# A change to a kernel

A Trainium2 kernel in raw Bass. Each change is traced through the code before it is run; then its result is given, and at the end why.

## The inputs

From the reference program:

~~~python
kernel_name = 'mk_vit_tower_cls_d1_tok_img1024_r4_055836'
~~~

The reference program's inputs, by name, type and shape:

~~~text
x: float32 [32, 3, 96, 96]
cls_tok: float32 [1, 1, 256]
L0_tok_cls_token: float32 [1, 1, 256]
L0_tok_cls_pos_embedding: float32 [1, 1, 256]
L0_tok_ln1_g: float32 [768]
L0_tok_ln1_b: float32 [768]
L0_tok_W: float32 [768, 256]
L0_tok_bias: float32 [256]
L0_tok_ln2_g: float32 [256]
L0_tok_ln2_b: float32 [256]
L0_attn_wq: float32 [256, 256]
L0_attn_bq: float32 [256]
L0_attn_wk: float32 [256, 256]
L0_attn_bk: float32 [256]
L0_attn_wv: float32 [256, 256]
L0_attn_bv: float32 [256]
L0_attn_wo: float32 [256, 256]
L0_attn_bo: float32 [256]
L0_attn_wfq: float32 [256, 256]
L0_attn_bfq: float32 [256]
L0_attn_wfg: float32 [256, 256]
L0_attn_bfg: float32 [256]
L0_attn_up: float32 [16, 1, 16]
L0_attn_uz: float32 [16, 1, 16]
L0_ffn_gate_w: float32 [256, 8]
L0_ffn_gate_b: float32 [8]
L0_ffn_expert_w: float32 [8, 256, 512]
L0_ffn_expert_b: float32 [8, 512]
L0_ffn_out_w: float32 [512, 256]
L0_ffn_out_b: float32 [256]
~~~

## The kernel

This version passes the check below. Parts that the changes do not touch are left out, as marked.

~~~python
import numpy as np
import concourse.bass as bass
from concourse import mybir
from concourse.alu_op_type import AluOpType as ALU
from contextlib import ExitStack
F32 = mybir.dt.float32
F32R = mybir.dt.float32r
U32 = mybir.dt.uint32
ACT = mybir.ActivationFunctionType
AX = mybir.AxisListType
BATCH, CH, IMG, PATCH = 32, 3, 96, 16
GRID = IMG // PATCH
DIM = 256
PDIM = CH * PATCH * PATCH
KC = DIM // 128
PC = PDIM // 128
SEQ = GRID * GRID + 2
HEADS, HD = 16, 16
HH = HEADS // 2
EXPERTS, HID = 8, 512
HC = HID // 128
IMGS = 3
TOK = IMGS * SEQ
TILES = -(-BATCH // IMGS)
EPS = 1e-5
PAIR = 2 * SEQ
HALF = HH * SEQ
ROOT2 = float(np.sqrt(2.0))
C_ID, C_PE, C_J, C_MASK, C_IOTA, C_SEL = 0, 128, 384, 992, 993, 1001
C_END = C_SEL + TOK
L_G1, L_B1, L_BQ, L_BK, L_BFQ, L_BFG, L_BV = 0, 6, 12, 14, 16, 18, 20
L_UPZ, L_GATE, L_EB = 22, 86, 102
L_END = L_EB + HC * EXPERTS
R_BIAS, R_G2, R_BO, R_OB, R_GB = 0, 256, 512, 768, 1024
R_END = 1032
def vit_tower(nc, x, w_patch, w_attn, w_exp, w_out, consts, cols, rows, heads4, out):
    es = ExitStack()
    with es:
        def sb(name, shape, dt=F32):
            return es.enter_context(nc.sbuf_tensor(name, shape, dt))
        def sem(name):
            return es.enter_context(nc.semaphore(name))
        cst = sb("cst", [128, C_END])
        col = sb("col", [128, L_END])
        row = sb("row", [TOK, R_END])
# ... lines 46 to 50 left out
        wa_hi = sb("wa_hi", [128, 6, KC, DIM], F32R)
        wa_lo = sb("wa_lo", [128, 6, KC, DIM], F32R)
        WQ, WK, WV, WFQ, WO, WFG = range(6)
# ... lines 54 to 57 left out
        fold_hi = sb("fold_hi", [128, EXPERTS, KC, DIM], F32R)
        fold_lo = sb("fold_lo", [128, EXPERTS, KC, DIM], F32R)
        fold_bias = sb("fold_bias", [EXPERTS, DIM])
        jmat = sb("jmat", [4 * HEADS, HEADS * SEQ], F32R)
        bias1 = sb("bias1", [TOK, DIM])
        extra = sb("extra", [TOK, DIM])
        bias_o = sb("bias_o", [TOK, DIM])
# ... lines 65 to 80 left out
        gamma2 = sb("gamma2", [TOK, DIM])
# ... lines 82 to 84 left out
        st3 = sb("st3", [TOK, 6])
        mv3 = sb("mv3", [TOK, 2])
        ve3 = sb("ve3", [TOK, 1])
        rs3 = sb("rs3", [TOK, 1])
        hn = sb("hn", [TOK, DIM])
        hT_hi = sb("hT_hi", [128, KC, TOK], F32R)
        hT_lo = sb("hT_lo", [128, KC, TOK], F32R)
        q = sb("q", [128, KC, TOK])
        q_hi = sb("q_hi", [128, KC, IMGS, TOK], F32R)
        q_lo = sb("q_lo", [128, KC, IMGS, TOK], F32R)
        k = sb("k", [128, KC, TOK])
        k_s = sb("k_s", [128, 2, KC, TOK], F32R)
        k_bd = sb("k_bd", [128, 2 * KC, HH, TOK], F32R)
        v_s = sb("v_s", [TOK, 2, HH, 2, HD])
        v_bd = sb("v_bd", [PAIR, IMGS, DIM])
        gsum = sb("gsum", [128, KC, IMGS])
        glo_hi = sb("glo_hi", [128, KC, IMGS], F32R)
        glo_lo = sb("glo_lo", [128, KC, IMGS], F32R)
        cth = sb("cth", [128, KC, TOK])
        epz = sb("epz", [TOK, 2 * HEADS])
        epz1 = sb("epz1", [TOK, HEADS])
        rp = sb("rp", [TOK, HEADS])
        sp = sb("sp", [TOK, 2 * HEADS])
        sp4 = sb("sp4", [TOK, 4 * HEADS], F32R)
        spT = sb("spT", [4 * HEADS, TOK], F32R)
        sq = sb("sq", [TOK, HEADS, SEQ])
# ... lines 111 to 125 left out
        un = sb("un", [TOK, DIM])
        uT_hi = sb("uT_hi", [128, KC, TOK], F32R)
        uT_lo = sb("uT_lo", [128, KC, TOK], F32R)
        logit = sb("logit", [TOK, EXPERTS])
        top = sb("top", [TOK, 8])
        topi = sb("topi", [TOK, 8], U32)
        topf = sb("topf", [TOK, 1])
        hot = sb("hot", [TOK, EXPERTS])
        hotT = sb("hotT", [EXPERTS, TOK])
        acc = sb("acc", [TOK, 2, DIM])
        biases = sb("biases", [TOK, DIM])
        res = sb("res", [TOK, DIM])
        bank = [es.enter_context(nc.psum_tensor(f"bank{i}", [128, 512], F32)) for i in range(8)]
        ident = cst[:, C_ID:C_ID + 128]
        idtok = cst[0:TOK, C_ID:C_ID + TOK]
# ... lines 141 to 146 left out
        ebT = col[:, L_EB:L_EB + HC * EXPERTS].rearrange("p (k n) -> p k n", k=HC)
        done = {name: sem("s_" + name) for name in """ld_cst ld_col ld_row ld_head4 ld_wp ld_wa ld_wout
            zeros nhalf bias_cols wp_hi wp_lo wa_hi wa_lo gate_hi gate_lo jmat
            mm_bias1 mm_bias_o mm_extra mm_fb bias1 bias_o extra gamma2 fold_bias
            mm_fold fold_hi fold_lo
            ld_x st1 mv1 ve1 rs1 xn mm_xT xT_hi xT_lo mm_y y st2 mv2 ve2 rs2 yg h h_res
            st3 mv3 ve3 rs3 hn mm_hT hT_hi hT_lo mm_q q q_hi q_lo mm_k k k_hi k_lo k_bd
            mm_v v_s v_bd gsum glo_hi glo_lo mm_c cth mm_pz epz epz1 rp sps spn sp_hi sp_lo mm_spT spT
            mm_g mm_s sq sc smax sd ex ssum rsum pr mm_pT pT mm_ctx ctx_hi ctx_lo mm_o h2
            st4 mv4 ve4 rs4 un mm_uT uT_hi uT_lo mm_lg logit top topi topf hot mm_f acc
            mm_hotT hotT mm_fbias biases res stored""".split()}
        ld_wexp = [sem(f"s_ld_wexp{n}") for n in range(2)]
        block = es.enter_context(nc.Block())
        def free(eng, semaphore, n):
            if not (isinstance(n, int) and n <= 0):
                eng.wait_ge(semaphore, n)
        def flat(t):
            return t.rearrange("p c t -> p (c t)")
        def diag(t, j):
            base = t[:, j, 0, 0:SEQ]
            return bass.AP(base.tensor, base.offset, [base.ap[0], [TOK + SEQ, IMGS], [1, SEQ]])
        def images(t, j):
            return t[:, j, :].rearrange("p (g t) -> p g t", g=IMGS)
        def wait_apart(eng, semaphore, n, settled):
            if not isinstance(n, int):
                eng.wait_ge(settled, 1)
            eng.wait_ge(semaphore, n)
        def has_next(i):
            return not (isinstance(i, int) and i >= TILES - 1)
        def run(eng, iteration):
            iteration(0, True, False, False)
            iteration(1, True, True, False)
            iteration(2, True, True, True)
            with eng.Fori(3, TILES - 2) as i:
                iteration(i, True, True, True)
            iteration(TILES - 2, True, True, True)
            iteration(TILES - 1, True, True, True)
            iteration(TILES, False, True, True)
            iteration(TILES + 1, False, False, True)
        @block.sync
        def _(sync):
            sync.dma_start(xt[:], x[0:TOK, :]).then_inc(done["ld_x"], 16)
            sync.dma_start(wp[:], w_patch).then_inc(done["ld_wp"], 16)
            sync.wait_ge(done["xn"], 1)
            sync.dma_start(xt[:], x[TOK:2 * TOK, :]).then_inc(done["ld_x"], 16)
            sync.dma_start(wa[:], w_attn).then_inc(done["ld_wa"], 16)
            def load_experts(n):
                if n >= 2:
                    sync.wait_ge(done["mm_fold"], 2 * n - 2)
                at = 2 * (n % 2)
                sync.dma_start(wexp[:, :, at:at + 2, :], w_exp[:, :, 2 * n:2 * n + 2, :]).then_inc(ld_wexp[n % 2], 16)
            load_experts(0)
            load_experts(1)
            def iteration(i, a, b, c):
                if a:
                    if isinstance(i, int) and i == 0:
                        load_experts(2)
                        load_experts(3)
                    if isinstance(i, int) and i == 0:
                        sync.wait_ge(done["zeros"], 4)
                    sync.wait_ge(done["k_lo"], i + 1)
                    free(sync, done["smax"], i)
                    for hd in range(HH):
                        part = slice(hd * HD, (hd + 1) * HD)
                        sync.dma_start(
                            k_bd[part, :, hd, :].bitcast(F32),
                            k_s[part].rearrange("p a k t -> p (a k) t").bitcast(F32)).then_inc(done["k_bd"], 16)
                    if not (isinstance(i, int) and i >= TILES - 2):
                        patches = x[bass.ds((i + 2) * TOK, TOK), :]
                        sync.wait_ge(done["xn"], i + 2)
                        sync.dma_start(xt[:], patches).then_inc(done["ld_x"], 16)
                    free(sync, done["mm_ctx"], i)
                    sync.wait_ge(done["v_s"], i + 1)
                    for g in range(IMGS):
                        for par in range(2):
                            sync.dma_start(v_bd[par * SEQ:(par + 1) * SEQ, g, :],
                                           v_s[g * SEQ:(g + 1) * SEQ, par].rearrange("p a b d -> p (a b d)"))\
                                .then_inc(done["v_bd"], 16)
                if c:
                    sync.wait_ge(done["res"], i - 1)
                    sync.dma_start(out[bass.ds((i - 2) * TOK, TOK), :], res[:]).then_inc(done["stored"], 16)
            run(sync, iteration)
            sync.wait_ge(done["stored"], 16 * TILES)
        @block.gpsimd
        def _(pool):
            pool.dma_start(cst[:], consts).then_inc(done["ld_cst"], 16)
            pool.memset(nhalf[:], -0.5).then_inc(done["nhalf"], 1)
            pool.memset(q_hi[:].bitcast(F32), 0.0).then_inc(done["zeros"], 1)
            pool.memset(q_lo[:].bitcast(F32), 0.0).then_inc(done["zeros"], 1)
            pool.memset(v_s[:], 0.0).then_inc(done["zeros"], 1)
            pool.memset(k_bd[:].bitcast(F32), 0.0).then_inc(done["zeros"], 1)
            pool.wait_ge(done["nhalf"], 1)
            def rstd(out_ap, in_ap, ready, result, n):
                pool.wait_ge(ready, n)
                pool.tensor_tensor(out_ap, in_ap, nhalf[:], ALU.pow).then_inc(result, 1)
            rstd(rs1[:], ve1[:], done["ve1"], done["rs1"], 1)
            def iteration(i, a, b, c):
                if a:
                    rstd(rs2[:], ve2[:], done["ve2"], done["rs2"], i + 1)
                    rstd(rs3[:], ve3[:], done["ve3"], done["rs3"], i + 1)
                if b:
                    pool.wait_ge(done["smax"], i)
                    pool.tensor_tensor(sd[:], sc[:], smax[:].unsqueeze(2).to_broadcast([TOK, HEADS, SEQ]),
                                       ALU.subtract).then_inc(done["sd"], 1)
                if b:
                    pool.wait_ge(done["rsum"], i)
                    free(pool, done["mm_pT"], 2 * (i - 1))
                    pool.tensor_tensor(pr[:], ex[:], rsum[:].unsqueeze(2).to_broadcast([TOK, HEADS, SEQ]),
                                       ALU.mult).then_inc(done["pr"], 1)
                if a:
                    pool.wait_ge(done["q_hi"], i + 1)
                    for j in range(KC):
                        pool.tensor_tensor(diag(q_lo, j), images(q, j), diag(q_hi, j).bitcast(F32),
                                           ALU.subtract).then_inc(done["q_lo"], 1)
                    if has_next(i):
                        rstd(rs1[:], ve1[:], done["ve1"], done["rs1"], i + 2)
                if b:
                    rstd(rs4[:], ve4[:], done["ve4"], done["rs4"], i)
                if a:
                    if isinstance(i, int) and i == 0:
                        pool.wait_ge(done["bias_o"], 1)
                    pool.wait_ge(done["h"], i + 1)
                    free(pool, done["h2"], i)
                    pool.tensor_tensor(h_res[:], h[:], bias_o[:], ALU.add).then_inc(done["h_res"], 1)
            run(pool, iteration)
        @block.scalar
        def _(act):
            act.dma_start(col[:], cols).then_inc(done["ld_col"], 16)
# ... lines 275 to 288 left out
            def fold_hi_part(e0, e1):
                for e in range(e0, e1):
                    act.wait_ge(done["mm_fold"], e + 1)
                    act.copy(fold_hi[:, e].rearrange("p k d -> p (k d)"), bank[2 + e % 2][:, :]).then_inc(done["fold_hi"], 1)
            def patches_hi(n, tile):
                act.wait_ge(done["mm_xT"], 2 * tile + n + 1)
                if n == 0:
                    free(act, done["mm_y"], tile)
                act.copy(flat(xT_hi[:, 3 * n:3 * n + 3, :]), bank[n][:, 0:3 * TOK]).then_inc(done["xT_hi"], 1)
            def iteration(i, a, b, c):
                first = isinstance(i, int) and i == 0
                def exponentials():
                    act.wait_ge(done["sd"], i)
                    free(act, done["pr"], i - 1)
                    act.activation(ex[:], sd[:], ACT.Exp).then_inc(done["ex"], 1)
# ... lines 304 to 332 left out
                    free(act, done["mm_fbias"], i - 2)
                    act.copy(hotT[:], bank[7][0:EXPERTS, 0:TOK]).then_inc(done["hotT"], 1)
                if a:
                    act.wait_ge(done["mm_q"], i + 1)
                    if first:
                        act.wait_ge(done["bias_cols"], 2)
                        act.wait_ge(done["zeros"], 4)
                    for m in range(KC):
                        ins = act.activation(q[:, m, :], bank[0][:, m * TOK:(m + 1) * TOK], ACT.Identity,
                                             bias=col[:, L_BQ + m:L_BQ + m + 1])
                    ins.then_inc(done["q"], 1)
                    act.wait_ge(done["q"], i + 1)
                    for m in range(KC):
                        ins = act.copy(diag(q_hi, m), images(q, m))
                    ins.then_inc(done["q_hi"], 1)
                if c:
                    act.wait_ge(done["mm_fbias"], i - 1)
                    free(act, done["res"], i - 2)
                    act.copy(biases[:], bank[6][0:TOK, 0:DIM]).then_inc(done["biases"], 1)
                if a:
                    act.wait_ge(done["mm_k"], i + 1)
                    for m in range(KC):
                        ins = act.activation(k[:, m, :], bank[1][:, m * TOK:(m + 1) * TOK], ACT.Identity,
                                             bias=bk4[:, m:m + 1], scale=0.25)
                    ins.then_inc(done["k"], 1)
                    act.wait_ge(done["k"], i + 1)
                    free(act, done["k_bd"], 16 * HH * i)
                    act.copy(k_s[:, 0], k[:]).then_inc(done["k_hi"], 1)
                    act.wait_ge(done["mm_v"], i + 1)
                    free(act, done["v_bd"], 6 * 16 * i)
                    pv = bank[0][0:TOK, 0:DIM].rearrange("p (a b d) -> p a b d", a=HH, b=2)
                    for par in range(2):
                        ins = act.copy(v_s[:, par, :, par, :], pv[:, :, par, :])
                    ins.then_inc(done["v_s"], 1)
                if b:
                    for n in range(2):
                        act.wait_ge(done["mm_pT"], 2 * (i - 1) + n + 1)
                        if n == 0:
                            free(act, done["mm_ctx"], i - 1)
                        act.copy(flat(pT[:, n * HH // 2:(n + 1) * HH // 2, :]), bank[6 + n][0:PAIR, 0:HH // 2 * TOK])\
                            .then_inc(done["pT"], 1)
                if a:
                    act.wait_ge(done["mm_c"], i + 1)
                    for m in range(KC):
                        ins = act.activation(cth[:, m, :], bank[1][:, m * TOK:(m + 1) * TOK], ACT.Tanh, bias=bf[:, m:m + 1])
                    ins.then_inc(done["cth"], 1)
                if b:
# ... lines 380 to 390 left out
        def _(pe):
            def mm3(o, left, right):
                last = len(left) - 1
                for n, ((lh, ll), (rh, rl)) in enumerate(zip(left, right)):
                    pe.matmul(o, lh, rh, start=(n == 0), stop=False)
                    pe.matmul(o, lh, rl, start=False, stop=False)
                    ins = pe.matmul(o, ll, rh, start=False, stop=(n == last))
                return ins
# ... lines 399 to 417 left out
            def fold(e0, e1):
                for e in range(e0, e1):
                    pe.wait_ge(ld_wexp[e // 2 % 2], 16 * (e // 4 + 1))
                    if e >= 2:
                        pe.wait_ge(done["fold_lo"], e - 1)
                    for m in range(KC):
                        for j in range(HC):
                            ins = pe.matmul(bank[2 + e % 2][:, m * DIM:(m + 1) * DIM],
                                            wexp[:, j, e % 4, m * 128:(m + 1) * 128], wout[:, j, :],
                                            start=(j == 0), stop=(j == HC - 1))
                    ins.then_inc(done["mm_fold"], 1)
            def transpose_patches(n, tile):
                pe.wait_ge(done["xn"], tile + 1)
                for j in range(3):
                    ins = pe.transpose(bank[n][:, j * TOK:(j + 1) * TOK],
                                       xn[:, (3 * n + j) * 128:(3 * n + j + 1) * 128], idtok)
                ins.then_inc(done["mm_xT"], 1)
            def iteration(i, a, b, c):
                first = isinstance(i, int) and i == 0
                hT = [(hT_hi[:, j, :], hT_lo[:, j, :]) for j in range(KC)]
                uT = [(uT_hi[:, j, :], uT_lo[:, j, :]) for j in range(KC)]
                def weights(which, m):
                    return [tuple(w[:, which, j, m * 128:(m + 1) * 128] for w in (wa_hi, wa_lo)) for j in range(KC)]
                def project(bk, which, result):
                    for m in range(KC):
                        ins = mm3(bank[bk][:, m * TOK:(m + 1) * TOK], weights(which, m), hT)
                    ins.then_inc(result, 1)
                def experts(n):
                    for e in (2 * n, 2 * n + 1):
                        ins = mm3(bank[2 + n % 2][0:TOK, (e % 2) * DIM:(e % 2 + 1) * DIM], uT,
                                  [(fold_hi[:, e, j, :], fold_lo[:, e, j, :]) for j in range(KC)])
                    ins.then_inc(done["mm_f"], 1)
# ... lines 450 to 462 left out
                    pe.transpose(bank[7][0:4 * HEADS, 0:TOK], sp4[:].bitcast(F32), idtok).then_inc(done["mm_spT"], 1)
                if c:
                    pe.wait_ge(done["un"], i - 1)
                    for j in range(KC):
                        ins = pe.transpose(bank[2][:, j * TOK:(j + 1) * TOK], un[:, j * 128:(j + 1) * 128], idtok)
                    ins.then_inc(done["mm_uT"], 1)
                if b:
                    pe.wait_ge(done["spT"], i)
                    for n in range(2):
                        pe.matmul(bank[6 + n][0:TOK, 0:HALF], spT[:], jmat[:, n * HALF:(n + 1) * HALF],
                                  start=True, stop=True).then_inc(done["mm_g"], 1)
                    pe.wait_ge(done["k_bd"], 16 * HH * i)
                    free(pe, done["h2"], i - 1)
                    for n in range(2):
                        o = bank[4 + n][0:TOK, 0:HALF].rearrange("p (a b) -> p a b", a=HH)
                        keys = [tuple(k_bd[:, KC * w + n, :, g * SEQ:(g + 1) * SEQ] for w in range(2))
                                for g in range(IMGS)]
                        mm3(o, [(q_hi[:, n, g, :], q_lo[:, n, g, :]) for g in range(IMGS)],
                            keys).then_inc(done["mm_s"], 1)
                if c:
                    pe.wait_ge(done["uT_lo"], i - 1)
                    free(pe, done["acc"], EXPERTS * (i - 2))
                    if isinstance(i, int) and i == 2:
                        pe.wait_ge(done["fold_lo"], EXPERTS)
                    mm3(bank[3][0:TOK, 0:EXPERTS], uT,
                        [(gate_hi[:, j, :], gate_lo[:, j, :]) for j in range(KC)]).then_inc(done["mm_lg"], 1)
                    experts(0)
                if isinstance(i, int) and i < 2:
                    fold(4 * i, 4 * i + 4)
                if a:
                    pe.wait_ge(done["hn"], i + 1)
                    for j in range(KC):
                        ins = pe.transpose(bank[0][:, j * TOK:(j + 1) * TOK], hn[:, j * 128:(j + 1) * 128], idtok)
                    ins.then_inc(done["mm_hT"], 1)
                if c:
                    pe.wait_ge(done["logit"], i - 1)
                    experts(1)
                    pe.wait_ge(done["hot"], i - 1)
                    pe.transpose(bank[7][0:EXPERTS, 0:TOK], hot[:], idtok).then_inc(done["mm_hotT"], 1)
                if a:
                    if first:
                        pe.wait_ge(done["wa_lo"], 6)
                    pe.wait_ge(done["hT_lo"], i + 1)
                    project(0, WQ, done["mm_q"])
                if c:
                    pe.wait_ge(done["hotT"], i - 1)
                    pe.matmul(bank[6][0:TOK, 0:DIM], hotT[:], fold_bias[:], start=True, stop=True)\
                        .then_inc(done["mm_fbias"], 1)
                if a:
                    project(1, WK, done["mm_k"])
                    pe.wait_ge(done["q"], i + 1)
                    mm3(bank[0][0:TOK, 0:DIM], hT, [(wa_hi[:, WV, j, :], wa_lo[:, WV, j, :]) for j in range(KC)])\
                        .then_inc(done["mm_v"], 1)
                if b:
                    if c:
                        pe.wait_ge(done["biases"], i - 1)
                    pe.wait_ge(done["pr"], i)
# ... lines 520 to 522 left out
                            ins = pe.transpose(bank[6 + n][0:PAIR, j * TOK:(j + 1) * TOK], pair, idtok)
                        ins.then_inc(done["mm_pT"], 1)
                if a:
                    pe.wait_ge(done["k"], i + 1)
                    pe.wait_ge(done["q_lo"], KC * (i + 1))
                    pe.wait_ge(done["glo_lo"], i + 1)
                    both = [tuple(diag(t, j) for t in (q_hi, q_lo)) for j in range(KC)] + \
                        [tuple(t[:, j, :].unsqueeze(2).to_broadcast([128, IMGS, SEQ]) for t in (glo_hi, glo_lo))
                         for j in range(KC)]
                    for m in range(KC):
                        o = bank[1][:, m * TOK:(m + 1) * TOK].rearrange("p (g t) -> p g t", g=IMGS)
                        ins = mm3(o, weights(WFQ, m) + weights(WFG, m), both)
                    ins.then_inc(done["mm_c"], 1)
                if b:
                    pe.wait_ge(done["pT"], 2 * i)
                    pe.wait_ge(done["v_bd"], 6 * 16 * i)
# ... lines 539 to 544 left out
                                            pT[:, j, g * SEQ:(g + 1) * SEQ], start=True, stop=True)
                    ins.then_inc(done["mm_ctx"], 1)
                if a:
                    if has_next(i):
                        pe.wait_ge(done["v_s"], i + 1)
                        transpose_patches(0, i + 1)
                    pe.wait_ge(done["cth"], i + 1)
                    for j in range(KC):
# ... lines 553 to 570 left out
        def _(dve):
            def stats(in_ap, st, s_st, mv, s_mv, ve, s_ve, n):
                dve.bn_stats(st, in_ap).then_inc(s_st, 1)
                wait_apart(dve, s_st, n, done["ve1"])
                dve.bn_aggr(mv[:], st).then_inc(s_mv, 1)
                dve.wait_ge(s_mv, n)
                dve.tensor_scalar(ve[:], mv[:, 1:2], EPS, None, ALU.add).then_inc(s_ve, 1)
            def normalise(o, in_ap, mv, rs, s_rs, n, result):
                dve.wait_ge(s_rs, n)
                dve.tensor_scalar(o, in_ap, mv[:, 0:1], rs[:], ALU.subtract, ALU.mult).then_inc(result, 1)
            def ln1(n):
                dve.wait_ge(done["ld_x"], 16 * n)
                for c in range(2):
                    ins = dve.bn_stats(st1[:, c, :], xt[:, c * 384:(c + 1) * 384])
                ins.then_inc(done["st1"], 1)
                wait_apart(dve, done["st1"], n, done["ve1"])
                dve.bn_aggr(mv1[:], st1[:].rearrange("p a b -> p (a b)")).then_inc(done["mv1"], 1)
                dve.wait_ge(done["mv1"], n)
                dve.tensor_scalar(ve1[:], mv1[:, 1:2], EPS, None, ALU.add).then_inc(done["ve1"], 1)
# ... lines 590 to 605 left out
            dve.tensor_tensor(extra[:], bank[6][0:TOK, 0:DIM], pe_pos, ALU.add).then_inc(done["extra"], 1)
            dve.tensor_scalar(gamma2[:], row[:, R_G2:R_G2 + DIM], patch_mask, None, ALU.mult).then_inc(done["gamma2"], 1)
# ... lines 608 to 618 left out
                dve.wait_ge(done["mm_fb"], 1)
                dve.tensor_tensor(fold_bias[:], bank[7][0:EXPERTS, 0:DIM], row[0:EXPERTS, R_OB:R_OB + DIM], ALU.add)\
                    .then_inc(done["fold_bias"], 1)
            def fold_lo_part(e0, e1):
                for e in range(e0, e1):
                    dve.wait_ge(done["fold_hi"], e + 1)
                    o, hi = (t[:, e].rearrange("p k d -> p (k d)") for t in (fold_lo, fold_hi))
                    dve.tensor_tensor(o, bank[2 + e % 2][:, :], hi.bitcast(F32), ALU.subtract).then_inc(done["fold_lo"], 1)
            def split_lo(t_lo, t_hi, psum, s_hi, n, result):
                dve.wait_ge(s_hi, n)
                dve.tensor_tensor(t_lo, psum, t_hi.bitcast(F32), ALU.subtract).then_inc(result, 1)
            def patches_lo(n, tile):
                split_lo(flat(xT_lo[:, 3 * n:3 * n + 3, :]), flat(xT_hi[:, 3 * n:3 * n + 3, :]),
                         bank[n][:, 0:3 * TOK], done["xT_hi"], 2 * tile + n + 1, done["xT_lo"])
            def iteration(i, a, b, c):
                first = isinstance(i, int) and i == 0
                def experts(n):
                    dve.wait_ge(done["mm_f"], 4 * (i - 2) + n + 1)
                    for e in (2 * n, 2 * n + 1):
                        psum = bank[2 + n % 2][0:TOK, (e % 2) * DIM:(e % 2 + 1) * DIM]
                        which = 1 if e in (3, 5, 7) else 0
                        before = acc[:, which, :]
                        if e == 0:
                            before = h2[:]
                        elif e == 3:
                            dve.wait_ge(done["biases"], i - 1)
                            before = biases[:]
                        else:
                            dve.wait_ge(done["acc"], EXPERTS * (i - 2) + (e if e <= 2 else e - 1))
                        dve.scalar_tensor_tensor(acc[:, which, :], psum, hot[:, e:e + 1], before,
                                                 ALU.mult, ALU.add).then_inc(done["acc"], 1)
                def scores(n):
                    dve.wait_ge(done["mm_s"], 2 * (i - 1) + n + 1)
                    dve.wait_ge(done["sq"], 2 * (i - 1) + n + 1)
                    dve.tensor_tensor(flat(sc[:, n * HH:(n + 1) * HH, :]), bank[4 + n][0:TOK, 0:HALF],
                                      flat(sq[:, n * HH:(n + 1) * HH, :]), ALU.subtract).then_inc(done["sc"], 1)
# ... lines 655 to 688 left out
                    fold_lo_part(4 * i, 4 * i + 4)
                if c:
                    dve.wait_ge(done["mm_lg"], i - 1)
                    dve.tensor_tensor(logit[:], bank[3][0:TOK, 0:EXPERTS], row[:, R_GB:R_GB + EXPERTS], ALU.add)\
                        .then_inc(done["logit"], 1)
                    wait_apart(dve, done["logit"], i - 1, done["ve1"])
                    dve.max(top[:], logit[:]).then_inc(done["top"], 1)
# ... lines 696 to 717 left out
                if c:
                    experts(1)
                if a:
                    dve.wait_ge(done["gsum"], i + 1)
                    dve.tensor_scalar(glo_hi[:], gsum[:], 1.0 / SEQ, None, ALU.mult).then_inc(done["glo_hi"], 1)
                    dve.wait_ge(done["glo_hi"], i + 1)
                    dve.scalar_tensor_tensor(glo_lo[:], gsum[:], 1.0 / SEQ, glo_hi[:].bitcast(F32),
                                             ALU.mult, ALU.subtract).then_inc(done["glo_lo"], 1)
                    dve.wait_ge(done["k_hi"], i + 1)
                    dve.tensor_tensor(k_s[:, 1], k[:], k_s[:, 0].bitcast(F32), ALU.subtract).then_inc(done["k_lo"], 1)
# ... lines 728 to 743 left out
                    dve.tensor_scalar(epz1[:], epz[:, HEADS:2 * HEADS], 1.0, None, ALU.add).then_inc(done["epz1"], 1)
                    dve.tensor_scalar(sp[:, 0:HEADS], epz[:, 0:HEADS], 1.0, ROOT2 / SEQ, ALU.add, ALU.mult)\
                        .then_inc(done["sps"], 1)
                if b:
                    dve.wait_ge(done["h2"], i)
                    stats(h2[:], st4[:], done["st4"], mv4, done["mv4"], ve4, done["ve4"], i)
                if a:
# ... lines 751 to 753 left out
                    dve.wait_ge(done["rp"], i + 1)
                    dve.scalar_tensor_tensor(sp[:, HEADS:2 * HEADS], sp[:, 0:HEADS], -float(SEQ), rp[:],
                                             ALU.mult, ALU.mult).then_inc(done["spn"], 1)
                if a and has_next(i):
                    patches_lo(1, i + 1)
                if a:
                    dve.wait_ge(done["spn"], i + 1)
                    dve.tensor_copy(sp4[:, 0:2 * HEADS], sp[:]).then_inc(done["sp_hi"], 1)
# ... lines 762 to 765 left out
                    normalise(un[:], h2[:], mv4, rs4, done["rs4"], i, done["un"])
                if c:
                    experts(3)
                    dve.wait_ge(done["acc"], EXPERTS * (i - 1))
                    free(dve, done["stored"], 16 * (i - 2))
                    dve.tensor_tensor(res[:], acc[:, 0, :], acc[:, 1, :], ALU.add).then_inc(done["res"], 1)
            run(dve, iteration)
def _constants():
    c = np.zeros((128, C_END), np.float32)
    c[:, C_ID:C_ID + 128] = np.eye(128)
    omega = np.arange(DIM // 4, dtype=np.float32) / np.float32(DIM // 4 - 1)
    omega = (np.float32(1.0) / np.float32(10000.0) ** omega).astype(np.float32)
    yy, xx = np.meshgrid(np.arange(GRID), np.arange(GRID), indexing="ij")
    yo = yy.reshape(-1)[:, None].astype(np.float32) * omega[None]
    xo = xx.reshape(-1)[:, None].astype(np.float32) * omega[None]
    pe = np.concatenate((np.sin(xo), np.cos(xo), np.sin(yo), np.cos(yo)), axis=1)
    for g in range(IMGS):
        c[g * SEQ + 2:(g + 1) * SEQ, C_PE:C_PE + DIM] = pe
        c[g * SEQ + 2:(g + 1) * SEQ, C_MASK] = 1.0
        c[0, C_SEL + g * SEQ + 2:C_SEL + (g + 1) * SEQ] = 1.0
        c[1, C_SEL + g * SEQ] = 1.0
        c[2:4, C_SEL + g * SEQ + 1] = 1.0
    for hd in range(HEADS):
        at = slice(C_J + hd * SEQ, C_J + (hd + 1) * SEQ)
        for part in range(2):
            c[2 * HEADS * part + hd, at] = np.arange(SEQ)
            c[2 * HEADS * part + HEADS + hd, at] = 1.0
    c[:, C_IOTA:C_IOTA + EXPERTS] = np.arange(EXPERTS)
    return c
def kernel(**inputs):
# ... lines 796 to 802 left out
    def chunks(w):
        return w.reshape(-1, 128, *w.shape[1:]).swapaxes(0, 1)
    def patch_order(w):
        return w.reshape(PATCH * PATCH, CH, *w.shape[1:]).swapaxes(0, 1).reshape(PDIM, *w.shape[1:])
# ... lines 807 to 831 left out
    args = [nc.dram_tensor(k, v.shape, F32, kind="ExternalInput").ap() for k, v in arrays.items()]
    args.append(nc.dram_tensor("out", (TILES * TOK, DIM), F32, kind="ExternalOutput").ap())
# ... lines 834 to 837 left out
~~~

## The check

Each version is built for the chip and then run in the instruction-level simulator with its race detector on. The run must end, and the outputs must be finite and agree with the reference within bounds. A version can fail by a data race, a semaphore race, a deadlock, NaN or inf, wrong values, a read of memory that it has not written, or a refusal by the build. The simulator fills memory that was never written with NaN and refuses most reads of bytes that still belong to an earlier tile. The race detector takes semaphore waits and drains, with what follows from them, as order. Queue order serves between TensorE's matmuls and transposes, except in the row-tile case below; on another engine it does not order a compute instruction's write after an earlier compute instruction's read, whatever the distance. It also counts as data races, when nothing orders them, two engines on one PSUM bank and 32-partition quadrant, reads included; two matmuls from different row tiles of one tiling mode into one bank and quadrant; and two Pool instructions in which different Q7 cores both read or both write the same 16 partitions, the cores being counted from each operand's start partition. A wait on an engine's compute instruction covers its earlier compute instructions. Most reads of SBUF or PSUM bytes last written under another tensor's name are refused, padding included.

## Change 1, to the kernel above

~~~diff
--- before.py
+++ after.py
@@ -58,6 +58,8 @@
         fold_hi = sb("fold_hi", [128, EXPERTS, KC, DIM], F32R)
         fold_lo = sb("fold_lo", [128, EXPERTS, KC, DIM], F32R)
         fold_bias = sb("fold_bias", [EXPERTS, DIM])
+        fbias_hi = sb("fbias_hi", [EXPERTS, DIM], F32R)
+        fbias_lo = sb("fbias_lo", [EXPERTS, DIM], F32R)
         jmat = sb("jmat", [4 * HEADS, HEADS * SEQ], F32R)
         bias1 = sb("bias1", [TOK, DIM])
         extra = sb("extra", [TOK, DIM])
@@ -89,17 +91,20 @@
         hn = sb("hn", [TOK, DIM])
         hT_hi = sb("hT_hi", [128, KC, TOK], F32R)
         hT_lo = sb("hT_lo", [128, KC, TOK], F32R)
+        qk = sb("qk", [TOK, 2, DIM])
         q = sb("q", [128, KC, TOK])
-        q_hi = sb("q_hi", [128, KC, IMGS, TOK], F32R)
-        q_lo = sb("q_lo", [128, KC, IMGS, TOK], F32R)
+        q_hi = sb("q_hi", [128, KC, TOK], F32R)
+        q_lo = sb("q_lo", [128, KC, TOK], F32R)
+        q_bd = sb("q_bd", [128, 2 * KC, IMGS, TOK], F32R)
         k = sb("k", [128, KC, TOK])
         k_s = sb("k_s", [128, 2, KC, TOK], F32R)
         k_bd = sb("k_bd", [128, 2 * KC, HH, TOK], F32R)
         v_s = sb("v_s", [TOK, 2, HH, 2, HD])
         v_bd = sb("v_bd", [PAIR, IMGS, DIM])
         gsum = sb("gsum", [128, KC, IMGS])
-        glo_hi = sb("glo_hi", [128, KC, IMGS], F32R)
-        glo_lo = sb("glo_lo", [128, KC, IMGS], F32R)
+        glo_hi = sb("glo_hi", [128, KC, IMGS, SEQ], F32R)
+        glo_lo = sb("glo_lo", [128, KC, IMGS, SEQ], F32R)
+        craw = sb("craw", [TOK, DIM])
         cth = sb("cth", [128, KC, TOK])
         epz = sb("epz", [TOK, 2 * HEADS])
         epz1 = sb("epz1", [TOK, HEADS])
@@ -131,7 +136,7 @@
         topi = sb("topi", [TOK, 8], U32)
         topf = sb("topf", [TOK, 1])
         hot = sb("hot", [TOK, EXPERTS])
-        hotT = sb("hotT", [EXPERTS, TOK])
+        hotT = sb("hotT", [EXPERTS, TOK], F32R)
         acc = sb("acc", [TOK, 2, DIM])
         biases = sb("biases", [TOK, DIM])
         res = sb("res", [TOK, DIM])
@@ -147,11 +152,11 @@
         ebT = col[:, L_EB:L_EB + HC * EXPERTS].rearrange("p (k n) -> p k n", k=HC)
         done = {name: sem("s_" + name) for name in """ld_cst ld_col ld_row ld_head4 ld_wp ld_wa ld_wout
             zeros nhalf bias_cols wp_hi wp_lo wa_hi wa_lo gate_hi gate_lo jmat
-            mm_bias1 mm_bias_o mm_extra mm_fb bias1 bias_o extra gamma2 fold_bias
+            mm_bias1 mm_bias_o mm_extra mm_fb bias1 bias_o extra gamma2 fold_bias fbias_hi fbias_lo
             mm_fold fold_hi fold_lo
             ld_x st1 mv1 ve1 rs1 xn mm_xT xT_hi xT_lo mm_y y st2 mv2 ve2 rs2 yg h h_res
-            st3 mv3 ve3 rs3 hn mm_hT hT_hi hT_lo mm_q q q_hi q_lo mm_k k k_hi k_lo k_bd
-            mm_v v_s v_bd gsum glo_hi glo_lo mm_c cth mm_pz epz epz1 rp sps spn sp_hi sp_lo mm_spT spT
+            st3 mv3 ve3 rs3 hn mm_hT hT_hi hT_lo mm_qk qt kt q q_hi q_lo q_bd mm_k k k_hi k_lo k_bd
+            mm_v v_s v_bd gsum glo_hi glo_lo mm_c craw mm_cT cth mm_pz epz epz1 rp sps spn sp_hi sp_lo mm_spT spT
             mm_g mm_s sq sc smax sd ex ssum rsum pr mm_pT pT mm_ctx ctx_hi ctx_lo mm_o h2
             st4 mv4 ve4 rs4 un mm_uT uT_hi uT_lo mm_lg logit top topi topf hot mm_f acc
             mm_hotT hotT mm_fbias biases res stored""".split()}
@@ -167,6 +172,8 @@
             return bass.AP(base.tensor, base.offset, [base.ap[0], [TOK + SEQ, IMGS], [1, SEQ]])
         def images(t, j):
             return t[:, j, :].rearrange("p (g t) -> p g t", g=IMGS)
+        def means():
+            return gsum[:].rearrange("p k g -> p (k g)").unsqueeze(2).to_broadcast([128, KC * IMGS, SEQ])
         def wait_apart(eng, semaphore, n, settled):
             if not isinstance(n, int):
                 eng.wait_ge(settled, 1)
@@ -203,7 +210,7 @@
                         load_experts(2)
                         load_experts(3)
                     if isinstance(i, int) and i == 0:
-                        sync.wait_ge(done["zeros"], 4)
+                        sync.wait_ge(done["zeros"], 3)
                     sync.wait_ge(done["k_lo"], i + 1)
                     free(sync, done["smax"], i)
                     for hd in range(HH):
@@ -231,8 +238,7 @@
         def _(pool):
             pool.dma_start(cst[:], consts).then_inc(done["ld_cst"], 16)
             pool.memset(nhalf[:], -0.5).then_inc(done["nhalf"], 1)
-            pool.memset(q_hi[:].bitcast(F32), 0.0).then_inc(done["zeros"], 1)
-            pool.memset(q_lo[:].bitcast(F32), 0.0).then_inc(done["zeros"], 1)
+            pool.memset(q_bd[:].bitcast(F32), 0.0).then_inc(done["zeros"], 1)
             pool.memset(v_s[:], 0.0).then_inc(done["zeros"], 1)
             pool.memset(k_bd[:].bitcast(F32), 0.0).then_inc(done["zeros"], 1)
             pool.wait_ge(done["nhalf"], 1)
@@ -255,9 +261,7 @@
                                        ALU.mult).then_inc(done["pr"], 1)
                 if a:
                     pool.wait_ge(done["q_hi"], i + 1)
-                    for j in range(KC):
-                        pool.tensor_tensor(diag(q_lo, j), images(q, j), diag(q_hi, j).bitcast(F32),
-                                           ALU.subtract).then_inc(done["q_lo"], 1)
+                    pool.tensor_tensor(q_lo[:], q[:], q_hi[:].bitcast(F32), ALU.subtract).then_inc(done["q_lo"], 1)
                     if has_next(i):
                         rstd(rs1[:], ve1[:], done["ve1"], done["rs1"], i + 2)
                 if b:
@@ -268,6 +272,10 @@
                     pool.wait_ge(done["h"], i + 1)
                     free(pool, done["h2"], i)
                     pool.tensor_tensor(h_res[:], h[:], bias_o[:], ALU.add).then_inc(done["h_res"], 1)
+                if c:
+                    pool.wait_ge(done["acc"], EXPERTS * (i - 1))
+                    free(pool, done["stored"], 16 * (i - 2))
+                    pool.tensor_tensor(res[:], acc[:, 0, :], acc[:, 1, :], ALU.add).then_inc(done["res"], 1)
             run(pool, iteration)
         @block.scalar
         def _(act):
@@ -333,37 +341,40 @@
                     free(act, done["mm_fbias"], i - 2)
                     act.copy(hotT[:], bank[7][0:EXPERTS, 0:TOK]).then_inc(done["hotT"], 1)
                 if a:
-                    act.wait_ge(done["mm_q"], i + 1)
+                    act.wait_ge(done["mm_qk"], i + 1)
+                    for which, result in ((0, "qt"), (1, "kt")):
+                        act.copy(qk[:, which], bank[1][0:TOK, which * DIM:(which + 1) * DIM]).then_inc(done[result], 1)
+                if c:
+                    act.wait_ge(done["mm_fbias"], i - 1)
+                    free(act, done["res"], i - 2)
+                    act.copy(biases[:], bank[6][0:TOK, 0:DIM]).then_inc(done["biases"], 1)
+                if a:
                     if first:
                         act.wait_ge(done["bias_cols"], 2)
-                        act.wait_ge(done["zeros"], 4)
+                        act.wait_ge(done["zeros"], 3)
+                    act.wait_ge(done["mm_k"], i + 1)
                     for m in range(KC):
-                        ins = act.activation(q[:, m, :], bank[0][:, m * TOK:(m + 1) * TOK], ACT.Identity,
+                        ins = act.activation(q[:, m, :], bank[1][:, m * TOK:(m + 1) * TOK], ACT.Identity,
                                              bias=col[:, L_BQ + m:L_BQ + m + 1])
                     ins.then_inc(done["q"], 1)
                     act.wait_ge(done["q"], i + 1)
+                    act.copy(q_hi[:], q[:]).then_inc(done["q_hi"], 1)
                     for m in range(KC):
-                        ins = act.copy(diag(q_hi, m), images(q, m))
-                    ins.then_inc(done["q_hi"], 1)
-                if c:
-                    act.wait_ge(done["mm_fbias"], i - 1)
-                    free(act, done["res"], i - 2)
-                    act.copy(biases[:], bank[6][0:TOK, 0:DIM]).then_inc(done["biases"], 1)
-                if a:
-                    act.wait_ge(done["mm_k"], i + 1)
-                    for m in range(KC):
-                        ins = act.activation(k[:, m, :], bank[1][:, m * TOK:(m + 1) * TOK], ACT.Identity,
+                        ins = act.activation(k[:, m, :], bank[1][:, (KC + m) * TOK:(KC + m + 1) * TOK], ACT.Identity,
                                              bias=bk4[:, m:m + 1], scale=0.25)
                     ins.then_inc(done["k"], 1)
-                    act.wait_ge(done["k"], i + 1)
-                    free(act, done["k_bd"], 16 * HH * i)
-                    act.copy(k_s[:, 0], k[:]).then_inc(done["k_hi"], 1)
+                    act.wait_ge(done["gsum"], i + 1)
+                    act.activation(glo_hi[:].rearrange("p k g t -> p (k g) t"), means(), ACT.Copy, scale=1.0 / SEQ)\
+                        .then_inc(done["glo_hi"], 1)
                     act.wait_ge(done["mm_v"], i + 1)
                     free(act, done["v_bd"], 6 * 16 * i)
                     pv = bank[0][0:TOK, 0:DIM].rearrange("p (a b d) -> p a b d", a=HH, b=2)
                     for par in range(2):
                         ins = act.copy(v_s[:, par, :, par, :], pv[:, :, par, :])
                     ins.then_inc(done["v_s"], 1)
+                    act.wait_ge(done["k"], i + 1)
+                    free(act, done["k_bd"], 16 * HH * i)
+                    act.copy(k_s[:, 0], k[:]).then_inc(done["k_hi"], 1)
                 if b:
                     for n in range(2):
                         act.wait_ge(done["mm_pT"], 2 * (i - 1) + n + 1)
@@ -373,6 +384,12 @@
                             .then_inc(done["pT"], 1)
                 if a:
                     act.wait_ge(done["mm_c"], i + 1)
+                    act.copy(craw[:], bank[0][0:TOK, 0:DIM]).then_inc(done["craw"], 1)
+                    for part, t in enumerate((q_hi, q_lo)):
+                        for j in range(KC):
+                            ins = act.copy(diag(q_bd, KC * part + j), images(t.bitcast(F32), j))
+                    ins.then_inc(done["q_bd"], 1)
+                    act.wait_ge(done["mm_cT"], i + 1)
                     for m in range(KC):
                         ins = act.activation(cth[:, m, :], bank[1][:, m * TOK:(m + 1) * TOK], ACT.Tanh, bias=bf[:, m:m + 1])
                     ins.then_inc(done["cth"], 1)
@@ -436,12 +453,11 @@
                 first = isinstance(i, int) and i == 0
                 hT = [(hT_hi[:, j, :], hT_lo[:, j, :]) for j in range(KC)]
                 uT = [(uT_hi[:, j, :], uT_lo[:, j, :]) for j in range(KC)]
-                def weights(which, m):
-                    return [tuple(w[:, which, j, m * 128:(m + 1) * 128] for w in (wa_hi, wa_lo)) for j in range(KC)]
-                def project(bk, which, result):
-                    for m in range(KC):
-                        ins = mm3(bank[bk][:, m * TOK:(m + 1) * TOK], weights(which, m), hT)
-                    ins.then_inc(result, 1)
+                def transpose(o, tokens, result):
+                    for j in range(KC):
+                        ins = pe.transpose(o[:, j * TOK:(j + 1) * TOK], tokens[:, j * 128:(j + 1) * 128], idtok)
+                    if result:
+                        ins.then_inc(result, 1)
                 def experts(n):
                     for e in (2 * n, 2 * n + 1):
                         ins = mm3(bank[2 + n % 2][0:TOK, (e % 2) * DIM:(e % 2 + 1) * DIM], uT,
@@ -463,39 +479,36 @@
                     pe.transpose(bank[7][0:4 * HEADS, 0:TOK], sp4[:].bitcast(F32), idtok).then_inc(done["mm_spT"], 1)
                 if c:
                     pe.wait_ge(done["un"], i - 1)
-                    for j in range(KC):
-                        ins = pe.transpose(bank[2][:, j * TOK:(j + 1) * TOK], un[:, j * 128:(j + 1) * 128], idtok)
-                    ins.then_inc(done["mm_uT"], 1)
+                    transpose(bank[2], un, done["mm_uT"])
                 if b:
                     pe.wait_ge(done["spT"], i)
                     for n in range(2):
                         pe.matmul(bank[6 + n][0:TOK, 0:HALF], spT[:], jmat[:, n * HALF:(n + 1) * HALF],
                                   start=True, stop=True).then_inc(done["mm_g"], 1)
+                    pe.wait_ge(done["q_bd"], i)
                     pe.wait_ge(done["k_bd"], 16 * HH * i)
                     free(pe, done["h2"], i - 1)
                     for n in range(2):
                         o = bank[4 + n][0:TOK, 0:HALF].rearrange("p (a b) -> p a b", a=HH)
                         keys = [tuple(k_bd[:, KC * w + n, :, g * SEQ:(g + 1) * SEQ] for w in range(2))
                                 for g in range(IMGS)]
-                        mm3(o, [(q_hi[:, n, g, :], q_lo[:, n, g, :]) for g in range(IMGS)],
+                        mm3(o, [(q_bd[:, n, g, :], q_bd[:, KC + n, g, :]) for g in range(IMGS)],
                             keys).then_inc(done["mm_s"], 1)
                 if c:
                     pe.wait_ge(done["uT_lo"], i - 1)
-                    free(pe, done["acc"], EXPERTS * (i - 2))
+                    pe.wait_ge(done["sq"], 2 * i if b else 2 * TILES)
                     if isinstance(i, int) and i == 2:
                         pe.wait_ge(done["fold_lo"], EXPERTS)
-                    mm3(bank[3][0:TOK, 0:EXPERTS], uT,
+                    mm3(bank[7][0:TOK, DIM:DIM + EXPERTS], uT,
                         [(gate_hi[:, j, :], gate_lo[:, j, :]) for j in range(KC)]).then_inc(done["mm_lg"], 1)
                     experts(0)
                 if isinstance(i, int) and i < 2:
                     fold(4 * i, 4 * i + 4)
                 if a:
                     pe.wait_ge(done["hn"], i + 1)
-                    for j in range(KC):
-                        ins = pe.transpose(bank[0][:, j * TOK:(j + 1) * TOK], hn[:, j * 128:(j + 1) * 128], idtok)
-                    ins.then_inc(done["mm_hT"], 1)
-                if c:
-                    pe.wait_ge(done["logit"], i - 1)
+                    transpose(bank[0], hn, done["mm_hT"])
+                if c:
+                    free(pe, done["acc"], EXPERTS * (i - 2))
                     experts(1)
                     pe.wait_ge(done["hot"], i - 1)
                     pe.transpose(bank[7][0:EXPERTS, 0:TOK], hot[:], idtok).then_inc(done["mm_hotT"], 1)
@@ -503,16 +516,20 @@
                     if first:
                         pe.wait_ge(done["wa_lo"], 6)
                     pe.wait_ge(done["hT_lo"], i + 1)
-                    project(0, WQ, done["mm_q"])
+                    mm3(bank[1][0:TOK, 0:2 * DIM].rearrange("p (w d) -> p w d", w=2), hT,
+                        [(wa_hi[:, WQ:WK + 1, j, :], wa_lo[:, WQ:WK + 1, j, :]) for j in range(KC)])\
+                        .then_inc(done["mm_qk"], 1)
                 if c:
                     pe.wait_ge(done["hotT"], i - 1)
-                    pe.matmul(bank[6][0:TOK, 0:DIM], hotT[:], fold_bias[:], start=True, stop=True)\
+                    pe.matmul(bank[6][0:TOK, 0:DIM], hotT[:], fbias_hi[:], start=True, stop=False)
+                    pe.matmul(bank[6][0:TOK, 0:DIM], hotT[:], fbias_lo[:], start=False, stop=True)\
                         .then_inc(done["mm_fbias"], 1)
                 if a:
-                    project(1, WK, done["mm_k"])
-                    pe.wait_ge(done["q"], i + 1)
                     mm3(bank[0][0:TOK, 0:DIM], hT, [(wa_hi[:, WV, j, :], wa_lo[:, WV, j, :]) for j in range(KC)])\
                         .then_inc(done["mm_v"], 1)
+                    pe.wait_ge(done["kt"], i + 1)
+                    transpose(bank[1], qk[:, 0], None)
+                    transpose(bank[1][:, KC * TOK:], qk[:, 1], done["mm_k"])
                 if b:
                     if c:
                         pe.wait_ge(done["biases"], i - 1)
@@ -523,16 +540,13 @@
                             ins = pe.transpose(bank[6 + n][0:PAIR, j * TOK:(j + 1) * TOK], pair, idtok)
                         ins.then_inc(done["mm_pT"], 1)
                 if a:
-                    pe.wait_ge(done["k"], i + 1)
-                    pe.wait_ge(done["q_lo"], KC * (i + 1))
+                    pe.wait_ge(done["v_s"], i + 1)
+                    pe.wait_ge(done["q_lo"], i + 1)
                     pe.wait_ge(done["glo_lo"], i + 1)
-                    both = [tuple(diag(t, j) for t in (q_hi, q_lo)) for j in range(KC)] + \
-                        [tuple(t[:, j, :].unsqueeze(2).to_broadcast([128, IMGS, SEQ]) for t in (glo_hi, glo_lo))
-                         for j in range(KC)]
-                    for m in range(KC):
-                        o = bank[1][:, m * TOK:(m + 1) * TOK].rearrange("p (g t) -> p g t", g=IMGS)
-                        ins = mm3(o, weights(WFQ, m) + weights(WFG, m), both)
-                    ins.then_inc(done["mm_c"], 1)
+                    mm3(bank[0][0:TOK, 0:DIM], [(q_hi[:, j, :], q_lo[:, j, :]) for j in range(KC)] +
+                        [tuple(t[:, j].rearrange("p g t -> p (g t)") for t in (glo_hi, glo_lo)) for j in range(KC)],
+                        [(wa_hi[:, which, j, :], wa_lo[:, which, j, :]) for which in (WFQ, WFG) for j in range(KC)])\
+                        .then_inc(done["mm_c"], 1)
                 if b:
                     pe.wait_ge(done["pT"], 2 * i)
                     pe.wait_ge(done["v_bd"], 6 * 16 * i)
@@ -545,8 +559,10 @@
                                             pT[:, j, g * SEQ:(g + 1) * SEQ], start=True, stop=True)
                     ins.then_inc(done["mm_ctx"], 1)
                 if a:
+                    pe.wait_ge(done["k"], i + 1)
+                    pe.wait_ge(done["craw"], i + 1)
+                    transpose(bank[1], craw, done["mm_cT"])
                     if has_next(i):
-                        pe.wait_ge(done["v_s"], i + 1)
                         transpose_patches(0, i + 1)
                     pe.wait_ge(done["cth"], i + 1)
                     for j in range(KC):
@@ -619,6 +635,11 @@
                 dve.wait_ge(done["mm_fb"], 1)
                 dve.tensor_tensor(fold_bias[:], bank[7][0:EXPERTS, 0:DIM], row[0:EXPERTS, R_OB:R_OB + DIM], ALU.add)\
                     .then_inc(done["fold_bias"], 1)
+                dve.wait_ge(done["fold_bias"], 1)
+                dve.tensor_copy(fbias_hi[:], fold_bias[:]).then_inc(done["fbias_hi"], 1)
+                dve.wait_ge(done["fbias_hi"], 1)
+                dve.tensor_tensor(fbias_lo[:], fold_bias[:], fbias_hi[:].bitcast(F32), ALU.subtract)\
+                    .then_inc(done["fbias_lo"], 1)
             def fold_lo_part(e0, e1):
                 for e in range(e0, e1):
                     dve.wait_ge(done["fold_hi"], e + 1)
@@ -689,7 +710,7 @@
                     fold_lo_part(4 * i, 4 * i + 4)
                 if c:
                     dve.wait_ge(done["mm_lg"], i - 1)
-                    dve.tensor_tensor(logit[:], bank[3][0:TOK, 0:EXPERTS], row[:, R_GB:R_GB + EXPERTS], ALU.add)\
+                    dve.tensor_tensor(logit[:], bank[7][0:TOK, DIM:DIM + EXPERTS], row[:, R_GB:R_GB + EXPERTS], ALU.add)\
                         .then_inc(done["logit"], 1)
                     wait_apart(dve, done["logit"], i - 1, done["ve1"])
                     dve.max(top[:], logit[:]).then_inc(done["top"], 1)
@@ -718,10 +739,9 @@
                 if c:
                     experts(1)
                 if a:
-                    dve.wait_ge(done["gsum"], i + 1)
-                    dve.tensor_scalar(glo_hi[:], gsum[:], 1.0 / SEQ, None, ALU.mult).then_inc(done["glo_hi"], 1)
                     dve.wait_ge(done["glo_hi"], i + 1)
-                    dve.scalar_tensor_tensor(glo_lo[:], gsum[:], 1.0 / SEQ, glo_hi[:].bitcast(F32),
+                    dve.scalar_tensor_tensor(glo_lo[:].rearrange("p k g t -> p (k g) t"), means(), 1.0 / SEQ,
+                                             glo_hi[:].rearrange("p k g t -> p (k g) t").bitcast(F32),
                                              ALU.mult, ALU.subtract).then_inc(done["glo_lo"], 1)
                     dve.wait_ge(done["k_hi"], i + 1)
                     dve.tensor_tensor(k_s[:, 1], k[:], k_s[:, 0].bitcast(F32), ALU.subtract).then_inc(done["k_lo"], 1)
@@ -744,6 +764,8 @@
                     dve.tensor_scalar(epz1[:], epz[:, HEADS:2 * HEADS], 1.0, None, ALU.add).then_inc(done["epz1"], 1)
                     dve.tensor_scalar(sp[:, 0:HEADS], epz[:, 0:HEADS], 1.0, ROOT2 / SEQ, ALU.add, ALU.mult)\
                         .then_inc(done["sps"], 1)
+                if a and has_next(i):
+                    patches_lo(1, i + 1)
                 if b:
                     dve.wait_ge(done["h2"], i)
                     stats(h2[:], st4[:], done["st4"], mv4, done["mv4"], ve4, done["ve4"], i)
@@ -754,8 +776,6 @@
                     dve.wait_ge(done["rp"], i + 1)
                     dve.scalar_tensor_tensor(sp[:, HEADS:2 * HEADS], sp[:, 0:HEADS], -float(SEQ), rp[:],
                                              ALU.mult, ALU.mult).then_inc(done["spn"], 1)
-                if a and has_next(i):
-                    patches_lo(1, i + 1)
                 if a:
                     dve.wait_ge(done["spn"], i + 1)
                     dve.tensor_copy(sp4[:, 0:2 * HEADS], sp[:]).then_inc(done["sp_hi"], 1)
@@ -766,9 +786,6 @@
                     normalise(un[:], h2[:], mv4, rs4, done["rs4"], i, done["un"])
                 if c:
                     experts(3)
-                    dve.wait_ge(done["acc"], EXPERTS * (i - 1))
-                    free(dve, done["stored"], 16 * (i - 2))
-                    dve.tensor_tensor(res[:], acc[:, 0, :], acc[:, 1, :], ALU.add).then_inc(done["res"], 1)
             run(dve, iteration)
 def _constants():
     c = np.zeros((128, C_END), np.float32)
~~~

### Trace

**Step 1. Hunks in order.** TOK = 114, SEQ = 38, HALF = 304, TILES = 11.
- Buffers: adds `fbias_hi/lo`, `qk`, `q_bd` [128,4,3,114] and `craw`; `q_hi/lo` shrink, `glo_hi/lo` widen, `hotT` becomes F32R.
- Semaphores: `mm_q` goes; `mm_qk qt kt q_bd craw mm_cT fbias_hi fbias_lo` come. `means()` is added.
- `zeros` goes from 4 increments to 3, in sync, pool and act.
- Pool: one whole-tile `q_lo`; `res` moves here from the Vector engine.
- Act: copies `qk` out of bank 1, `biases` moves ahead of q, q and k both come from bank 1, `glo_hi` is new, `k_hi` comes after `v_s`, then `craw` and the `q_bd` copies.
- PE: logits move to bank 7 columns 256:264; the `acc` wait moves; q/k go to bank 1; v, then c, to bank 0; `craw` is transposed into bank 1.
- Vector: bias split, logit source, `glo_lo`, earlier `patches_lo(1, i + 1)`, `res` removed.

**Step 2. Shapes.** The q/k product writes 114 x 512 fp32, exactly 2 KiB, one bank. `hT.T @ W` gives tokens by features. The four transposes end at column 456. For c, left is q0, q1, g0, g1 and right is WFQ0, WFQ1, WFG0, WFG1, so they pair correctly. `diag(q_bd, KC * part + j)` puts image g at g*114 + g*38, and PE reads `q_bd[:, n, g, :]` and `q_bd[:, KC + n, g, :]`. The numbers agree.

**Step 3. Bank 1.** Could PE overwrite q/k before act has copied them? `pe.wait_ge(done["kt"], i + 1)` stands before the transposes, and kt follows qt on act. The `craw` transposes wait for `k` and `craw`; k follows both reads. Act's tanh waits for `mm_cT`. Lines 553 to 570 are left out, but the printed accesses are ordered.

**Step 4. Bank 0.** v is written after PE's `hT_lo` wait. c is written after `v_s`, and `transpose_patches(0, i + 1)` after `craw`. Each reader is waited for.

**Step 5. Bank 7.** `mm_g` covers columns 0:304 of bank 7, overlapping the logits. PE waits `sq` ≥ 2*i; `scores` shows two increments per tile, so i = 2 needs 4 and has 4. At i = 12, b is false and the target is 22, the total of eleven tiles. Is the removed `logit` wait missed by `mm_hotT`? `pe.wait_ge(done["hot"], i - 1)` remains, and hot is derived from logit. Act's position for `sq` is in left-out lines; nothing printed makes it depend on `mm_lg`.

**Step 6. Banks 2 and 3.** The `acc` wait now precedes `experts(1)`, which writes bank 3. `experts(0)` writes bank 2, already guarded by `un` and `uT_lo`. For i = 2, `fold_lo` ≥ 8 is waited for first.

**Step 7. Reuse of q buffers.** Act reads `q_hi` for `q_bd` in trip i and rewrites it in trip i+1. Queue order alone does not order this on act. PE waits `q_bd` ≥ i+1 in trip i+1 before `mm_s`, then later signals `mm_k`, for which act waits before writing q and `q_hi`. The same chain protects `q_lo`: pool waits for the next `q_hi`. The `q_bd` write waits for `mm_c`, after that trip's `mm_s`. Zero fill is covered by `zeros` ≥ 3, matching three memsets.

**Step 8. glo, k, biases.** `means()` is [128,6,38]; both views agree. `glo_lo` waits for `glo_hi`, hence for act's gsum read. PE reads both after `glo_lo`, and act's next write comes after waiting for `mm_c`. `k_hi` waits for `k`, and PE's `k_bd` wait precedes the next `mm_k`. The `fbias` pair is made in the Vector prologue and carries its own waits; later `fold_lo` waits cover it, if the left-out call stands before the loop.

**Step 9. `res` on pool.** Pool reads acc after `pool.wait_ge(done["acc"], EXPERTS * (i - 1))`, so the data is ready. What then holds the Vector engine's next write to acc? In `experts`, e = 0 takes `before = h2[:]` and waits only for `mm_f`, then writes `acc[:, 0, :]`. Only e = 3 waits for `biases`, whose copy waits for `res` ≥ i-2. That protects half 1, and only from e = 3 on.

**Step 10. Steady trips.** Pool's `res` closes its trip i. In trip i+1 pool makes `rs2` and `rs3`; Vector's `hn` needs `rs3`, and so orders anything after it behind `res`. Its place is in left-out lines, but this may well protect trips with a true.

**Step 11. Last trips.** Trip 11 is `iteration(TILES, False, True, True)`: pool runs sd, pr, rs4, then `res` number 10, which waits acc ≥ 80 and reads both halves. Vector's `un` needs only `rs4`, which precedes `res`. Trip 12 is `iteration(TILES + 1, False, False, True)`: no rs2, rs3, sd, pr or rs4. PE waits `un` ≥ 11, `uT_lo` ≥ 11 and `sq` ≥ 22, then issues logits and `experts(0)`. Vector waits for `mm_lg`, forms logit, top and hot, waits `mm_f` ≥ 41 and writes `acc[:, 0, :]`. None of these follows `res` number 10. Act's `biases` waits `res` ≥ 10, but only after `mm_fbias`, and reaches Vector only at e = 3, after e = 0 to 2 have written half 0.

**Step 12. Why this held before.** With `res` on the Vector engine, trip 12's wait on that engine's own `logit` semaphore covered the earlier `res`. That cover vanishes when the reader sits on pool. A hidden wait on `res` in lines 696 to 717 would have had no purpose before and the diff adds none. Pool's read and Vector's e = 0 write to the same bytes are thus unordered, though far apart in time.

**Step 13. Rest.** `patches_lo(1)` moves earlier, before h2 statistics; it needs `xT_hi`, whose producer's calls are left out, and no printed line makes that wait on the moved-over work. `t.bitcast(F32)` is called on a tensor rather than a slice; no printed line settles it. New buffers add about 10 KiB per partition; the total cannot be formed.

**Step 14. Weighing.** Values and shapes look right. The fault met first should be a write-after-read race on `acc[:, 0, :]`, pool's `res` of trip 11 against Vector's e = 0 of trip 12, present on every schedule since it lacks any ordering chain. A data race is forecast.

Verdict before the run: it fails with a data race (chance of passing: 12 in 100).

### Result

The version passed the check.

## Why change 1 passed

A near version failed with a data race:

~~~text
PsumBankConflict: PSUM bank conflict (core 0): Activation READ(bank1) and the earlier PE WRITE(bank1) both use PSUM bank 1, partitions 0-31, and nothing orders them: the earlier instruction is PE instruction #87 and engine Activation is only synchronized with PE instructions through #85.
Prior Instruction I-932 :  PE Matmult out=[dt.float32@bank1_set+342:[[512, 128], [1, 114]]] in=[dt.float32@cst_set:[[1115, 114], [1, 114]], dt.float32@qk_set+384:[[512, 114], [1, 128]]] start_tensor_calc=True stop_tensor_calc=True is_transpose=True tile_size=(128, 128) tile_position=(0, 0)  update:S[s_mm_k]++1
[cut]
~~~

From that version to this one (the hunks that bear on the fault; one other is left out):

~~~diff
--- before.py
+++ after.py
@@ -156,5 +156,5 @@
             mm_fold fold_hi fold_lo
             ld_x st1 mv1 ve1 rs1 xn mm_xT xT_hi xT_lo mm_y y st2 mv2 ve2 rs2 yg h h_res
-            st3 mv3 ve3 rs3 hn mm_hT hT_hi hT_lo mm_qk qt kt mm_q q q_hi q_lo q_bd mm_k k k_hi k_lo k_bd
+            st3 mv3 ve3 rs3 hn mm_hT hT_hi hT_lo mm_qk qt kt q q_hi q_lo q_bd mm_k k k_hi k_lo k_bd
             mm_v v_s v_bd gsum glo_hi glo_lo mm_c craw mm_cT cth mm_pz epz epz1 rp sps spn sp_hi sp_lo mm_spT spT
             mm_g mm_s sq sc smax sd ex ssum rsum pr mm_pT pT mm_ctx ctx_hi ctx_lo mm_o h2
@@ -353,5 +353,5 @@
                         act.wait_ge(done["bias_cols"], 2)
                         act.wait_ge(done["zeros"], 3)
-                    act.wait_ge(done["mm_q"], i + 1)
+                    act.wait_ge(done["mm_k"], i + 1)
                     for m in range(KC):
                         ins = act.activation(q[:, m, :], bank[1][:, m * TOK:(m + 1) * TOK], ACT.Identity,
@@ -360,5 +360,4 @@
                     act.wait_ge(done["q"], i + 1)
                     act.copy(q_hi[:], q[:]).then_inc(done["q_hi"], 1)
-                    act.wait_ge(done["mm_k"], i + 1)
                     for m in range(KC):
                         ins = act.activation(k[:, m, :], bank[1][:, (KC + m) * TOK:(KC + m + 1) * TOK], ACT.Identity,
@@ -458,5 +457,6 @@
                     for j in range(KC):
                         ins = pe.transpose(o[:, j * TOK:(j + 1) * TOK], tokens[:, j * 128:(j + 1) * 128], idtok)
-                    ins.then_inc(result, 1)
+                    if result:
+                        ins.then_inc(result, 1)
                 def experts(n):
                     for e in (2 * n, 2 * n + 1):
@@ -529,5 +529,5 @@
                         .then_inc(done["mm_v"], 1)
                     pe.wait_ge(done["kt"], i + 1)
-                    transpose(bank[1], qk[:, 0], done["mm_q"])
+                    transpose(bank[1], qk[:, 0], None)
                     transpose(bank[1][:, KC * TOK:], qk[:, 1], done["mm_k"])
                 if b:
~~~

The place where the near version broke is bank 1, where PE transposes q into columns 0:228 and k into 228:456. The line that keeps it right is `act.wait_ge(done["mm_k"], i + 1)` ahead of the first `act.activation(q[:, m, :], bank[1]...`. The last k transpose raises `mm_k`, so a wait on it covers all four.

The near version waited there for `mm_q`, raised after the q half, and for `mm_k` only after the `q_hi` copy. PE could still be writing k while Activation read q: different columns, same bank. The message names the write: offset 342 is 3 * 114, input offset 384 is 256 + 128, and it updates `s_mm_k`, so it is the second k transpose, PE #87. Activation was synchronized only through #85, the q half. The message is cut before it names the reader, but the q activation is the only read of bank 1 that the near version places between its waits for `mm_q` and `mm_k`.

The deciding rule comes from the message and the Trainium skill's PSUM page: engines are kept apart by bank and quadrant, not address. That page reports wrong reads and `PSUM_COLLISION` for such a pair; the near version on a chip is not run.

On the other side, `pe.wait_ge(done["kt"], i + 1)` holds the transposes behind both `qk` copies, and `pe.wait_ge(done["k"], i + 1)` holds the `craw` transposes behind the q and k reads.

The trace in hindsight. The forecast was wrong. Step 11 said "None of these follows `res` number 10" and Step 12 called the pair unordered, assuming of lines 696 to 717 that "A hidden wait on `res`" would have had no purpose; Step 14 then made of it a race "present on every schedule". Step 11 had placed the write `acc[:, 0, :]` behind logit, top and hot, whose code is partly unprinted, as are Activation lines 304 to 332. The printed code gives no chain from pool's `res` of trip 11 to e = 0 of trip 12, but it cannot exclude one either. The checker reported no race in this version; which line orders the pair is not visible, and the pass says nothing of a chip here.

Step 3 reached bank 1 but closed too soon. It checked `kt`, `k` and `craw`, yet never asked which PE write may be in flight when Activation first reads q. The hunk replacing `mm_q` by `mm_k`, with `transpose(bank[1], qk[:, 0], None)` giving no increment, shows the answer: the read waits for all four transposes.

To carry over. When two results are packed into one PSUM bank and quadrant, check that the first read on another engine waits for every write there that is not itself held behind that read, not only for the columns it reads. A missing chain that could run through left-out lines is an open question, not a certain race.
